# A change to a kernel

A Trainium2 kernel in raw Bass. Each change is traced through the code before it is run; then its result is given, and at the end why.

## The inputs

From the reference program:

~~~python
kernel_name = 'mk_gnn_preln_d4_gnn_r16_704b61'
~~~

The reference program's inputs, by name, type and shape:

~~~text
x: float32 [512, 512]
src: int32 [16384]
dst: int32 [16384]
edge_type_2: int32 [16384]
edge_weight: float32 [16384]
node_vec1: float32 [512, 1]
L0_gnn_W_gcn: float32 [2, 512, 512]
L0_gnn_b_gcn: float32 [2, 512]
L0_gnn_W_mlp: float32 [2, 512, 512]
L0_gnn_b_mlp: float32 [2, 512]
L1_gnn_f_w1: float32 [64, 16]
L1_gnn_f_b1: float32 [16]
L1_gnn_f_w2: float32 [16, 16]
L1_gnn_f_b2: float32 [16]
L1_gnn_s1_w: float32 [4, 16, 512]
L1_gnn_s1_b: float32 [4, 512]
L1_gnn_b1_w: float32 [4, 16, 512]
L1_gnn_b1_b: float32 [4, 512]
L1_gnn_wq: float32 [4, 512, 512]
L1_gnn_bq: float32 [4, 512]
L1_gnn_wk: float32 [4, 512, 512]
L1_gnn_bk: float32 [4, 512]
L1_gnn_wv: float32 [4, 512, 512]
L1_gnn_bv: float32 [4, 512]
L1_gnn_wo: float32 [4, 512, 512]
L1_gnn_bo: float32 [4, 512]
L1_gnn_s2_w: float32 [4, 16, 512]
L1_gnn_s2_b: float32 [4, 512]
L1_gnn_b2_w: float32 [4, 16, 512]
L1_gnn_b2_b: float32 [4, 512]
L1_gnn_m_w1: float32 [4, 512, 512]
L1_gnn_m_b1: float32 [4, 512]
L1_gnn_m_w2: float32 [4, 512, 512]
L1_gnn_m_b2: float32 [4, 512]
L2_gnn_W: float32 [512, 512]
L2_gnn_b: float32 [512]
L2_gnn_diffusion_weights: float32 [4]
L3_gnn_basis1: float32 [30, 512, 512]
L3_gnn_att1: float32 [2, 30]
L3_gnn_gate_w1: float32 [2, 512, 1]
L3_gnn_root1: float32 [512, 512]
L3_gnn_bias1: float32 [512]
L3_gnn_basis2: float32 [30, 512, 512]
L3_gnn_att2: float32 [2, 30]
L3_gnn_gate_w2: float32 [2, 512, 1]
L3_gnn_root2: float32 [512, 512]
L3_gnn_bias2: float32 [512]
~~~

## The kernel

This version passes the check below. Parts that the changes do not touch are left out, as marked.

~~~python
from contextlib import ExitStack
import concourse.bass as bass
from concourse import mybir
ALU = mybir.AluOpType
ACT = mybir.ActivationFunctionType
AX = mybir.AxisListType
F32 = mybir.dt.float32
F32R = mybir.dt.float32r
I32 = mybir.dt.int32
I16 = mybir.dt.int16
U8 = mybir.dt.uint8
P = 128
NODES = 512
D = 512
NT = NODES // P
KT = D // P
EDGES = 16384
ET = EDGES // P
BODY = 4
TURNS = ET // BODY
SLOTS = 2 * BODY
HALF = P // 2
HALVES = NODES // HALF
# ... lines 24 to 32 left out
VECS = 6
# ... lines 34 to 36 left out
BLOCKS = 4
# ... lines 38 to 58 left out
RING = 7
# ... lines 60 to 68 left out
class Tiles:
    def __init__(self, names, base, banks=None):
        self.at = {n: j for j, n in enumerate(names)}
        self.base, self.n, self.banks = base, len(names), banks
        self.end = base + len(names)
    def bank(self, name):
        return self.banks[name] if self.banks else self.at[name] % RING
def l1_order(last, first=False):
    ln = lambda s, t: [("S" + s, t), ("B" + s, t)]
# ... lines 78 to 82 left out
        o = [("Ta", 1)] + ln("a", 2) + ln("a", 3) + [("v", 0), ("v", 1), ("Ta", 2), ("Ta", 3), ("v", 2)]
    o += [("q", 0), ("k", 0), ("v", 3)] + scores(0) + [("q", 1), ("k", 1)]
    for h in range(1, HEADS):
        o += PT(h - 1) + scores(h) + [("PV", h - 1)]
        if h + 1 < HEADS:
            o += [("q", h + 1), ("k", h + 1)]
    o += PT(HEADS - 1) + [("PV", HEADS - 1)]
    o += [("o", 0), ("o", 1)] + ln("b", 0) + ln("b", 1) + [("o", 2), ("Tb", 0), ("Tb", 1), ("o", 3)] + ln("b", 2) + ln("b", 3)
    o += [("Tb", 2), ("Tb", 3)]
    o += [("M", m) for m in range(KT)] + [("X", 0), ("X", 1)]
    if last:
        return o + [("X", 2), ("X", 3)]
    return o + ln("a", 0) + [("X", 2)] + ln("a", 1) + [("Ta", 0), ("X", 3)]
def program(nc, x_d, src_d, dst_d, type_d, w_d, noise_d, l0, l1, l2, l3, out_d, mix_d, ct_d, x_s):
    top = ExitStack()
    with top:
        def sb(name, shape, dt=F32, ctx=top):
            return ctx.enter_context(nc.sbuf_tensor(name, shape, dt))
# ... lines 101 to 107 stand in the diff
        n0 = Tiles(n0_names, pre.end)
        n0.banks = {n: (j + 4) % RING for n, j in n0.at.items()}
        turned = n0.n + 4
        order1 = l1_order(False)
        n1 = Tiles(order1, n0.end)
        n1.banks = {n: (j + turned) % RING for n, j in n1.at.items()}
        n1_first = Tiles(l1_order(False, True), n0.end)
        n1_first.banks = {n: (j + turned) % RING for n, j in n1_first.at.items()}
        assert n1.n % RING == 0 and n1_first.n == n1.n
        PER = n1.n
        n1_last = Tiles(l1_order(True), n1.base + (BLOCKS - 1) * PER)
# ... lines 119 to 128 stand in the diff
        HI_AHEAD = e
        HI1 = e + 1
        with_high = lambda order: {n: j for j, n in enumerate(n for n in order if n[0] in ("Ta", "v", "q", "k", "PT", "PV", "Tb", "M"))}
        hi1, hi1_first, hi1_last = with_high(order1), with_high(n1_first.at), with_high(n1_last.at)
        PERH = len(hi1)
        hi2, e = highs([n for n in n2.at if n[0] == "T" or n[1] < STEPS], HI1 + (BLOCKS - 1) * PERH + len(hi1_last))
        hi3, e = highs([n for n in n3.at if n[0] in ("T", "Z") or (n[0] == "R" and n[1] == 0)], e)
        sb("ahead_of_rows", [P, 32])
        x = sb("x", [P, NT, D])
        mask = sb("mask", [P, NT, NODES])
        xn0 = mask
        adj = sb("adj", [P, NT, NODES], U8)
        ident = sb("ident", [P, P])
        ones = sb("ones", [P, P])
        sel = sb("sel", [P, 7, P], F32R)
        stk = sb("stk", [P, NODES], F32R)
        bias_rows = sb("bias_rows", [P, D], F32R)
# ... lines 146 to 149 left out
        half = sb("half", [P, NT])
# ... lines 151 to 178 left out
        wh = [sb(f"wh{s}", [P, KT, D], F32R) for s in range(3)]
# ... lines 180 to 182 left out
        wl = [sb(f"wl{s}", [P, KT, D], F32R) for s in range(3)]
# ... lines 184 to 189 left out
        Araw = sb("Araw", [P, NT, NODES], ctx=unsplit)
# ... lines 191 to 243 left out
        hb_h = [sb(f"hb_h{i}", [P, NT, D], F32R, ctx=ec) for i in range(2)]
        hb_l = [sb("hb_l0", [P, NT, D], F32R, ctx=ec)]
        hb_l.append(sb("hb_l1", [P, NT, D], F32R, ctx=ec))
# ... lines 247 to 252 left out
        slope = sb("slope", [P, 2, D], ctx=ec)
        ln_c = sb("ln_c", [P, NT, NODES], ctx=ec)
        both = sb("both", [P, NT, NODES], ctx=ec)
# ... lines 256 to 295 left out
        ring = top.enter_context(nc.psum_tensor("ring", [P, RING, 512], F32))
# ... lines 297 to 307 left out
        tile_ready = sem("tile_ready")
        tile_taken = sem("tile_taken")
# ... lines 310 to 345 left out
        weight_hi = sem("weight_hi")
        weight_lo = sem("weight_lo")
# ... lines 348 to 383 left out
        slot = lambda w: (w + 2) % 3
        def last_use(w):
            if w < W1:
                return n0.base + n0.at[(("V", 3), ("Y", 3), ("U", 3), ("H", 1, 3))[w]]
            if w < W2:
                i, j = divmod(w - W1, 6)
                T = n1_last if i == BLOCKS - 1 else n1 if i else n1_first
                return n1.base + i * PER + T.at[(("v", "q", "k", "o", "M", "X")[j], 3)]
            if w == W2:
                return n2.base + n2.at[("A", 0, 3)]
# ... lines 394 to 417 left out
        def _(sp):
# ... lines 419 to 441 left out
            for j, name in enumerate(COLUMN_BIASES):
                at = (VECS + j * BLOCKS) * KT
                small(vec_rows[at:at + BLOCKS * KT, :], l1[name].rearrange("i (k p) -> (i k) p", p=P))
            vecs = [l0["b_mlp"][0:1], l0["b_mlp"][1:2]]
# ... lines 446 to 456 left out
            def load_cond(b, n, ready):
                if ready is not None:
                    sp.wait_ge(cond_ready, ready)
# ... lines 460 to 485 left out
            for g in range(GROUPS, EARLY_SETS * GROUPS):
                if g < PASS_GROUPS:
# ... lines 488 to 490 left out
                    elif g == PASS_GROUPS - 1:
                        for w in range(3):
                            sp.dma_start(wraw[slot(w)][:], weight_source(w)).then_inc(weight_loaded[slot(w)], 16)
# ... lines 494 to 508 left out
            def block_loads(i, nxt, last):
# ... lines 510 to 514 left out
                if i == 0:
                    sp.wait_ge(tile_taken, n0.base + n0.at[("H", 1, NT - 1)] + 1)
# ... lines 517 to 526 left out
                if last:
                    sp.wait_ge(tile_taken, n1.base + i * PER + n1.at[("PT", HEADS - 1, NT - 1)] + 1)
# ... lines 529 to 538 left out
            sp.wait_ge(tile_taken, n2.base)
# ... lines 540 to 547 left out
            for t in range(NT):
                sp.wait_ge(tile_taken, n3.base + n3.at[("R", 1, t)] + 1)
# ... lines 550 to 552 left out
        def _(pool):
# ... lines 554 to 559 left out
            for clear in (ident, ones, half, zero_l):
                v = clear[:].bitcast(F32) if clear is zero_l else clear[:]
                last = g.memset(v, 1.0 if clear is ones else -0.5 if clear is half else 0.0)
# ... lines 563 to 568 left out
            g.affine_select(out=ident[:], in_=ident[:], compare_op=ALU.not_equal, fill=1.0, base=0,
                            pattern=[[-1, P]], channel_multiplier=1).then_inc(const_ready, 1)
            g.affine_select(out=upto[:], in_=ones[:], compare_op=ALU.is_ge, fill=0.0, base=0,
# ... lines 572 to 586 left out
            for l in range(2):
                for r in range(2):
                    c = slice(0, WINDOW - STRIP // 2) if r == 0 else slice(WINDOW - STRIP // 2, WINDOW)
# ... lines 590 to 615 left out
            def low_part(w, s, ks):
                pool.wait_ge(weight_hi, w + 1)
                for k in ks:
                    last = g.tensor_tensor(wl[s][:, k, :], wraw[s][:, k, :], wh[s][:, k, :].bitcast(F32), ALU.subtract)
                if KT - 1 in ks:
                    last.then_inc(weight_lo, 1)
            def low_weight(w, s):
                low_part(w, s, range(KT))
            def inverse_root(n, t):
                pool.wait_ge(ln_var, n + 1)
                g.tensor_tensor(rstd[:, t:t + 1], ve[:, t:t + 1], half[:, 0:1], ALU.pow).then_inc(ln_rstd, 1)
# ... lines 627 to 634 left out
            low_weight(0, slot(0))
            low_weight(1, slot(1))
            pool.wait_ge(deg_step, 1)
            g.tensor_tensor(dg[:, 2, :], dg[:, 1, :], half[:], ALU.pow).then_inc(deg_pool, 1)
            pool.wait_ge(deg_step, 2 + 3 * NT)
            low_weight(2, slot(2))
            low_weight(3, slot(3))
            low_weight(W1, slot(W1))
            for j in range(NT):
                pool.wait_ge(tile_taken, n0.base + n0.at[("C", j)] + 1)
# ... lines 645 to 647 left out
                g.tensor_tensor(d, d, ident[:], ALU.add).then_inc(adj_step, 1)
# ... lines 649 to 654 left out
            low_part(W1 + 1, slot(W1 + 1), (0,))
            inverse_root(ENTRY_XL[2], 2)
            low_part(W1 + 1, slot(W1 + 1), (1,))
            inverse_root(ENTRY_XL[3], 3)
            low_part(W1 + 1, slot(W1 + 1), (2, 3))
            def block_lows(i, last):
                T = n1_last if last else n1 if i else n1_first
# ... lines 662 to 667 left out
                pool.wait_ge(tile_taken, b + T.at[("Ba", NT - 1) if i else ("v", NT - 1)] + 1)
# ... lines 669 to 676 left out
                for t in range(NT):
                    pool.wait_ge(tile_taken, b + T.at[("Bb", t)] + 1)
# ... lines 679 to 689 left out
            for w in (W3, W3 + 1):
                low_weight(w, slot(w))
            for t in range(NT):
                root_and_mean(INTO_L3 + t, t)
            low_weight(W3 + 2, slot(W3 + 2))
# ... lines 695 to 698 left out
            for w in range(W3 + 3, W3 + 6):
                low_weight(w, slot(w))
        @block.scalar
        def _(act):
# ... lines 703 to 707 left out
            def high_weight(s, turn_w):
                act.wait_ge(weight_loaded[s], turn_w * 16 + 16)
                a.activation(wh[s][:], wraw[s][:], ACT.Copy).then_inc(weight_hi, 1)
            def lw(w):
# ... lines 712 to 714 left out
                load_weight(slot(w), weight_source(w), last_use(w - 3) + 1 if w >= 3 else None)
            def hw(w):
                high_weight(slot(w), w // 3)
# ... lines 718 to 721 left out
            def bank(T, name):
                return ring[:, T.bank(name), :]
            def high(T, base, name, out, func=ACT.Copy, **kw):
                act.wait_ge(tile_ready, base + (T.at[name] + 1))
# ... lines 726 to 735 left out
            a.activation(ones_r[:], ones[:], ACT.Copy).then_inc(ones_ready, 1)
# ... lines 737 to 739 left out
            act.wait_ge(tile_ready, pre.base + pre.at["tab"] + 1)
            a.activation(vals[:, :, 1].bitcast(F32R), ring[:, pre.bank("tab"), 3 * P:4 * P], ACT.Copy).then_inc(whi_ready, 1)
# ... lines 742 to 752 left out
            def source_tiles(s, n, turn):
                counts = [ACT_OF[0] + 1] + [b - a for a, b in zip(ACT_OF, ACT_OF[1:])]
                at = lambda u: bass.ds(turn * BODY + u, 1)
                distance(s + ACT_OF[0], n + ACT_OF[0], at(ACT_OF[0]), counts[0])
                for k, u in enumerate(ACT_OF):
                    if k + 1 < len(ACT_OF):
                        distance(s + ACT_OF[k + 1], n + ACT_OF[k + 1], at(ACT_OF[k + 1]), counts[k + 1])
                    same_source(s + u, n + u, counts[k])
            def evict(m, r):
                c = slice(r * HALF, (r + 1) * HALF)
                a.activation(Araw[c, m, :], ring[HALF:P, 2 * r:2 * r + 1, :], ACT.Copy).then_inc(half_act, 1)
                a.activation(CT[1][c, m, :], ring[0:HALF, 2 * r + 1:2 * r + 2, :], ACT.Copy).then_inc(half_act, 1)
# ... lines 765 to 792 left out
            with act.If(count > SURE):
                with act.Fori(SURE // WORD, NEXT // WORD) as k:
                    later_units(k, count)
            with act.If(count > NEXT):
                with act.Fori(NEXT // WORD, WORDS) as k:
                    with act.If(count > k * WORD):
                        later_units(k, count)
            hw(0)
            with act.If(act.snap(held, min_val=0, max_val=1) > 0):
                act.wait_ge(half_ready, HALVES - 1)
                evict(slice(NT - 1, NT), 0)
            act.wait_ge(half_ready, HALVES)
            evict(slice(NT - 1, NT), 1)
            def layer_rows(t):
                act.wait_ge(ln_xn, t + 1)
                a.activation(xn0[:, t, :], x[:, t, :], ACT.Relu, bias=nmean[:, t:t + 1], scale=rstd[:, t:t + 1]).then_inc(h0_hi, 1)
            def layer_turned(t):
                high(n0, n0.base, ("T", t), hb_h[0][:, :, t * P:(t + 1) * P])
# ... lines 811 to 818 stand in the diff
            hw(1)
            take_set(NT)
            act.wait_ge(emb_step, 4)
            a.activation(rnd[:], noise[:], ACT.Sin, scale=TURN).then_inc(emb_act, 1)
            hw(2)
            for m in range(KT):
                high(n0, n0.base, ("V", m), hb_h[1][:, m, :])
            lw(3)
            act.wait_ge(tile_taken, n0.base + n0.at["z1"] + 1)
            a.activation(sil[0][:], sil[1][:], ACT.Exp, scale=-1.0).then_inc(emb_act, 1)
            for m in range(NT):
                act.wait_ge(deg_step, 7 + m)
                a.activation(An_h[:, m, :], Araw[:, m, :], ACT.Copy).then_inc(deg_act, 1)
            for t in range(NT):
                high(n0, n0.base, ("Y", t), hb_h[0][:, t, :])
            lw(4)
            hw(3)
            def log_counts(j):
# ... lines 837 to 841 left out
            def leak(l, t):
                act.wait_ge(tile_ready, n0.base + n0.at[("H", l, t)] + 1)
                if t >= 2 or l:
                    act.wait_ge(leaky_ready, 4 * l + t - 1)
                a.activation(slope[:, t % 2, :], bank(n0, ("H", l, t)), ACT.Copy, scale=0.01).then_inc(slope_ready, 1)
            for t in range(NT):
                leak(0, t)
                act.wait_ge(leaky_ready, t + 1)
                a.activation(hb_h[1][:, t, :], hv[:, t % 2, :], ACT.Copy).then_inc(hi_ready, 1)
            take_set(NT + 1)
            hw(4)
            for m in range(KT):
                high(n0, n0.base, ("G", m), hb_h[0][:, m, :])
            log_counts(0)
            log_counts(1)
            for m in range(KT):
                high(n0, n0.base, ("U", m), hb_h[1][:, m, :], ACT.Identity, bias=layer_bias[:, m:m + 1])
# ... lines 859 to 876 left out
            def block_highs(i, last, first=False):
                T = n1_last if last else n1_first if first else n1
# ... lines 879 to 888 left out
                def after(name):
                    return b + (T.at[name] + 1)
# ... lines 891 to 987 left out
            layer_in(n2, y2, y2T_h, 2 * NT)
            lw(W3 + 1)
            for t in range(NT):
                high(n2, n2.base, ("A", 0, t), cur_h[:, 0, t, :])
            lw(W3 + 2)
            take_set(SETS - 2)
            for k in range(1, STEPS):
                hw(W3 + k - 1)
                for t in range(NT):
                    high(n2, n2.base, ("A", k, t), cur_h[:, k % 2, t, :], ACT.Identity, scale=rinv[:, t:t + 1])
            hw(W3 + 2)
            layer_in(n3, y3, hT_h[0], 3 * NT)
# ... lines 1000 to 1003 left out
            for l in range(2):
                act.wait_ge(tile_ready, n3.base + n3.at[("g", l)] + 1)
                a.activation(gate_e[:], ring[0:2, n3.bank(("g", l)), :], ACT.Exp, scale=-1.0).then_inc(gate_exp, 1)
                act.drain().then_inc(tile_taken, 1)
                act.wait_ge(gate_step, 2 * l + 2)
                for r in range(2):
                    for t in range(NT):
                        high(n3, n3.base, ("Z", l, r, t), Z_h[:, r, t, :], ACT.Identity,
# ... lines 1012 to 1014 left out
                if l == 0:
                    hw(W3 + 3)
                    for m in range(KT):
                        high(n3, n3.base, ("R", 0, m), hT_h[1][:, m, :], ACT.Relu)
# ... lines 1019 to 1023 left out
        def _(dve):
# ... lines 1025 to 1027 left out
            def bank(T, name):
                return ring[:, T.bank(name), :]
            def ready(T, base, name):
                dve.wait_ge(tile_ready, base + (T.at[name] + 1))
            def taken(T, base, name):
                dve.wait_ge(tile_taken, base + (T.at[name] + 1))
# ... lines 1034 to 1085 left out
            ready(pre, pre.base, "tab")
# ... lines 1087 to 1092 left out
            ready(pre, pre.base, "flag")
# ... lines 1094 to 1098 left out
            ready(pre, pre.base, "rank")
# ... lines 1100 to 1103 left out
            for c in range(2):
                v.tensor_scalar(unit_at[:, c, :], iota[:, 0:UNITS], unit_rank[:, c:c + 1], f(unit_hit[:, c + 1:c + 2]), ALU.is_equal, ALU.mult)
                if c == 0:
                    taken(pre, pre.base, "rank")
# ... lines 1108 to 1111 left out
            ready(pre, pre.base, "words")
# ... lines 1113 to 1115 left out
            def selectors():
# ... lines 1117 to 1123 left out
                ready(n0, n0.base, "vecs")
                gates = bank(n0, "vecs")[:, 0:4 * KT].rearrange("p (l r k) -> p l k r", l=2, r=2)
                bias = bank(n0, "vecs")[:, 4 * KT:5 * KT].unsqueeze(2).broadcast_to([P, KT, 2])
# ... lines 1127 to 1129 left out
                v.tensor_copy(layer_bias[:], bank(n0, "vecs")[:, 5 * KT:6 * KT])
                v.tensor_copy(bias_columns[:], bank(n0, "vecs")[:, VECS * KT:VEC_ROWS].rearrange("p (j n) -> p j n", j=len(COLUMN_BIASES)))
# ... lines 1132 to 1134 left out
                taken(n0, n0.base, "vecs")
                dve.drain().then_inc(sel_step, 1)
            def bias_of_rows():
                ready(n0, n0.base, "c0")
                v.tensor_tensor(bias_raw[0:4, :], bias_raw[0:4, :], bank(n0, "c0")[0:4, :], ALU.add).then_inc(tile_taken, 1)
                taken(n0, n0.base, "c0")
# ... lines 1141 to 1153 left out
            def silu_argument():
                ready(n0, n0.base, "z1")
                v.tensor_scalar(sil[1][:], bank(n0, "z1")[0:COND, :], fb1[:], None, ALU.add).then_inc(tile_taken, 1)
# ... lines 1157 to 1163 left out
            def stack_conditioning():
                xn_c = selv[:, 0, 0:NT, :].rearrange("p a b -> p (a b)")
                ready(n0, n0.base, "z2")
                v.tensor_scalar(xn_c, bank(n0, "z2"), cb[:], None, ALU.add).then_inc(tile_taken, 1)
                taken(n0, n0.base, "z2")
# ... lines 1169 to 1181 left out
            def destination(half, s, e):
                at = iota[:, bass.ds(half * HALF, HALF)]
                out = ohd[:, s, :, :].rearrange("p a (b d) -> p (a b) d", b=2)
                return v.scalar_tensor_tensor(out, at.unsqueeze(1).broadcast_to([P, 4, HALF]), dstT[:, e],
                                              vals[:, e, :].rearrange("p a b -> p (a b)").unsqueeze(2).broadcast_to([P, 4, HALF]),
                                              ALU.is_equal, ALU.mult)
            def evict(m, r, done):
                c = slice(r * HALF, (r + 1) * HALF)
                v.tensor_copy(Csum[c, m, :], ring[0:HALF, 2 * r:2 * r + 1, :]).then_inc(half_dve, 1)
                dve.wait_ge(half_act, done * EVICTS + 1)
                v.tensor_tensor(Araw[c, m, :], ring[HALF:P, 2 * r + 1:2 * r + 2, :], Araw[c, m, :], ALU.add).then_inc(half_dve, 1)
            def unit(i, j, word):
# ... lines 1194 to 1197 left out
                half = dve.snap(half_no, min_val=0, max_val=HALVES - 1)
                for u in range(BODY):
# ... lines 1200 to 1202 left out
                    ins = destination(half, s, e)
# ... lines 1204 to 1233 left out
                    with dve.If(count > k * WORD):
                        later_units(k, count)
            dve.drain().then_inc(marks_made, 1)
            dve.wait_ge(x_loaded, 16)
            norm_stats(x[:, 0, :], 0, 0)
            norm_stats(x[:, 1, :], 1, 1)
            with dve.If(dve.snap(held, min_val=0, max_val=1) > 0):
                dve.wait_ge(half_ready, HALVES - 1)
                evict(slice(NT - 1, NT), 0, HALVES - 1)
            dve.wait_ge(half_ready, HALVES)
            evict(slice(NT - 1, NT), 1, HALVES)
            norm_stats(x[:, 2, :], 2, 2)
            norm_stats(x[:, 3, :], 3, 3)
            def low_of(name, out, hi):
                low(n0, n0.base, name, hi0[name], out, hi)
            for t in range(NT):
                c = slice(t * P, (t + 1) * P)
# ... lines 1251 to 1256 stand in the diff
            v.tensor_scalar(dg[:, 1, :], dg[:, 0, :], 1e-37, None, ALU.max).then_inc(deg_step, 1)
            dve.wait_ge(deg_pool, 1)
            v.scalar_tensor_tensor(dg[:, 3, :], dg[:, 0, :], 0.0, dg[:, 2, :], ALU.is_gt, ALU.mult).then_inc(deg_step, 1)
# ... lines 1260 to 1266 stand in the diff
            taken(n0, n0.base, "dinv")
            for m in range(NT):
                v.scalar_tensor_tensor(Araw[:, m, :], Araw[:, m, :], dg[:, 3, m:m + 1], D2[:], ALU.mult, ALU.mult).then_inc(deg_step, 1)
            silu_argument()
            bias_of_rows()
            for m in range(NT):
                dve.wait_ge(deg_act, m + 1)
                v.tensor_tensor(An_l[:, m, :], Araw[:, m, :], f(An_h[:, m, :]), ALU.subtract).then_inc(deg_step, 1)
            for t in range(2):
                low_of(("Y", t), hb_l[0][:, t, :], hb_h[0][:, t, :])
            silu()
            for t in range(2, NT):
                low_of(("Y", t), hb_l[0][:, t, :], hb_h[0][:, t, :])
            def counts(j):
                ready(n0, n0.base, ("C", j))
                C = bank(n0, ("C", j))
                v.tensor_scalar(mask[:, j, :], C, 0.0, NOEDGE, ALU.is_equal, ALU.mult).then_inc(cnt_step, 1)
# ... lines 1284 to 1286 left out
            def leaky(l, t):
                dve.wait_ge(slope_ready, 4 * l + t + 1)
                v.tensor_tensor(hv[:, t % 2, :], bank(n0, ("H", l, t)), slope[:, t % 2, :], ALU.max).then_inc(leaky_ready, 1)
                dve.wait_ge(leaky_ready, 4 * l + t + 1)
            for t in range(NT):
                leaky(0, t)
                dve.wait_ge(hi_ready, hi0[("H", 0, t)] + 1)
                v.tensor_tensor(hb_l[1][:, t, :], hv[:, t % 2, :], f(hb_h[1][:, t, :]), ALU.subtract).then_inc(tile_taken, 1)
# ... lines 1295 to 1297 left out
            for m in range(KT):
                low_of(("G", m), hb_l[0][:, m, :], hb_h[0][:, m, :])
# ... lines 1300 to 1302 left out
            for m in range(KT):
                low(n0, n0.base, ("U", m), hi0[("U", m)], hb_l[1][:, m, :], hb_h[1][:, m, :], func=ALU.add, scalar=layer_bias[:, m:m + 1])
# ... lines 1305 to 1320 left out
            def conditioned(T, b, s, t, n):
                dve.wait_ge(ln_mv, n + 1)
                ready(T, b, ("S" + s, t))
                v.scalar_tensor_tensor(yp[:, t, :], xl[:, t, :], mv[:, t, 0:1], bank(T, ("S" + s, t)), ALU.subtract,
                                       ALU.mult).then_inc(tile_taken, 1)
                dve.wait_ge(ln_rstd, n + 1)
                taken(T, b, ("S" + s, t))
                ready(T, b, ("B" + s, t))
                v.scalar_tensor_tensor(yp[:, t, :], yp[:, t, :], rstd[:, t:t + 1], bank(T, ("B" + s, t)), ALU.mult,
# ... lines 1330 to 1333 left out
            def first_layer_stats(t):
                taken(n0, n0.base, ("H", 1, t))
# ... lines 1336 to 1350 left out
            def attention_block(i, last, first=False):
                T = n1_last if last else n1_first if first else n1
# ... lines 1353 to 1359 left out
                def stats_of(n, name, t):
                    taken(T, b, (name, t))
                    norm_stats(xl[:, t, :], t, n)
                def transposed(s, t):
                    c = slice(t * P, (t + 1) * P)
# ... lines 1365 to 1367 left out
                def residual(name, t):
                    dve.wait_ge(row_biased, i * 2 * NT + (NT if name == "X" else 0) + t + 1)
                    ready(T, b, (name, t))
# ... lines 1371 to 1375 left out
                def masked(h):
                    if h == 1:
                        dve.wait_ge(x_stored, 16)
                    for j in range(NT):
                        ready(T, b, ("s", h, j))
# ... lines 1381 to 1471 left out
                for t in range(NT):
# ... lines 1473 to 1479 left out
                    else:
                        taken(T, b, ("X", t))
# ... lines 1482 to 1488 left out
            for t in range(NT):
                c = slice(t * P, (t + 1) * P)
                low(n2, n2.base, ("T", t), hi2[("T", t)], y2T_l[:, :, c], y2T_h[:, :, c])
            v.tensor_copy(adj_r[:], adj[:]).then_inc(l2_step, 1)
            for k in range(STEPS):
                for t in range(NT):
                    name = ("A", k, t)
                    dve.wait_ge(hi_ready, hi2[name] + 1)
                    if k == 0:
                        v.tensor_tensor(cur_l[:, 0, t, :], bank(n2, name), f(cur_h[:, 0, t, :]), ALU.subtract).then_inc(cur_ready, 1)
                        v.tensor_scalar(acc2[:, t, :], bank(n2, name), dw[:, 0:1], None, ALU.mult).then_inc(tile_taken, 1)
                    else:
                        v.scalar_tensor_tensor(cur_l[:, k % 2, t, :], bank(n2, name), rinv[:, t:t + 1], f(cur_h[:, k % 2, t, :]),
                                               ALU.mult, ALU.subtract).then_inc(cur_ready, 1)
                        taken(n2, n2.base, ("A", k - 1, t))
                        v.scalar_tensor_tensor(acc2[:, t, :], bank(n2, name), rdw[:, k - 1, t:t + 1], acc2[:, t, :], ALU.mult, ALU.add
                                               ).then_inc(tile_taken, 1)
            for t in range(NT):
                name = ("A", STEPS, t)
                ready(n2, n2.base, name)
                taken(n2, n2.base, ("A", STEPS - 1, t))
                v.scalar_tensor_tensor(acc2[:, t, :], bank(n2, name), rdw[:, STEPS - 1, t:t + 1], acc2[:, t, :], ALU.mult, ALU.add
                                       ).then_inc(tile_taken, 1)
                taken(n2, n2.base, name)
# ... lines 1513 to 1515 left out
            for t in range(NT):
                c = slice(t * P, (t + 1) * P)
                low(n3, n3.base, ("T", t), hi3[("T", t)], hT_l[0][:, :, c], hT_h[0][:, :, c])
# ... lines 1519 to 1521 left out
            for l in range(2):
# ... lines 1523 to 1527 left out
                for r in range(2):
                    for t in range(NT):
                        name = ("Z", l, r, t)
                        low(n3, n3.base, name, hi3[name], Z_l[:, r, t, :], Z_h[:, r, t, :], func=ALU.mult,
                            scalar=gate[:, 2 * t + r:2 * t + r + 1])
                for t in range(NT):
                    name = ("R", l, t)
                    if l == 0:
                        low(n3, n3.base, name, hi3[name], hT_l[1][:, t, :], hT_h[1][:, t, :], func=ALU.max, scalar=0.0)
                    else:
                        dve.wait_ge(end_biased, t + 1)
                        ready(n3, n3.base, name)
                        v.tensor_tensor(x[:, t, :], x[:, t, :], bank(n3, name), ALU.add).then_inc(tile_taken, 1)
        @block.tensor
        def _(pe):
            te = nc.tensor
            def begin(T, base, name):
                j = T.at[name]
                if j >= RING or T is not n0:
                    pe.wait_ge(tile_taken, base + (j - RING + 1))
                elif j == 0:
                    pe.wait_ge(tile_taken, base)
                return ring[:, T.bank(name), :]
            def taken(T, base, name):
                pe.wait_ge(tile_taken, base + (T.at[name] + 1))
            def multiply(out, pairs):
                for n, (l, r) in enumerate(pairs):
                    last = te.matmul(out, l, r, start=n == 0, stop=n == len(pairs) - 1)
                return last
            def three(lh, ll, rh, rl):
                return [(lh, rh), (lh, rl), (ll, rh)]
            def cols(ap, k, m):
                return ap[:, k, m * P:(m + 1) * P]
# ... lines 1561 to 1564 left out
            def transposes(out, ins):
                for n, ap in enumerate(ins):
                    last = te.transpose(out[:, n * P:(n + 1) * P], ap, ident[:])
                return last
            def mix_group(t, k):
# ... lines 1570 to 1574 left out
                for c in range(STRIPS):
                    ins = te.matmul(mix_ps[c * STRIP:(c + 1) * STRIP, :],
# ... lines 1577 to 1580 left out
            def mix_groups(count):
                for t, k in early[:count]:
                    mix_group(t, k)
                del early[:count]
# ... lines 1585 to 1587 left out
            transposes(ring[:, pre.bank("tab"), :], [efl[:, 0, :], efl[:, 1, :], efl[:, 2, :], ewt[:]]).then_inc(tile_ready, 1)
            pe.wait_ge(unit_step, 2)
            pe.wait_ge(ones_ready, 1)
            out = ring[:, pre.bank("flag"), :]
            pe.wait_ge(table_ready, 6)
            for c in range(2):
                of = slice(c * (HALVES // 2), (c + 1) * (HALVES // 2))
                te.matmul(out[:, 2 * c:2 * c + 2], turn_hit[:, of, :].rearrange("p m q -> p (m q)"), ones_r[:, 0:2], start=True, stop=True)
            pe.wait_ge(table_ready, 7)
            for c in range(2):
                of = slice(c * (HALVES // 2), (c + 1) * (HALVES // 2))
                last = te.matmul(out[:, 2 * c + 4:2 * c + 6], half_hit[:, of, :].rearrange("p m q -> p (m q)"), ones_r[:, 0:2], start=True, stop=True)
            last.then_inc(tile_ready, 1)
            taken(pre, pre.base, "flag")
            out = ring[:, pre.bank("rank"), :]
            te.matmul(out[:, 0:2], upto[:], unit_hit[:, 1:3], start=True, stop=False)
            te.matmul(out[:, 0:2], ones_r[:], unit_hit[:, 0:2], start=False, stop=True)
            te.matmul(out[:, 2:4], upto_half[:], unit_hit[:, 1:3], start=True, stop=True).then_inc(tile_ready, 1)
            out = ring[0:1, pre.bank("words"), :]
            for c in range(2):
                te.matmul(out[:, WORDS:WORDS + 2], unit_hit[:, c + 1:c + 2], ones_r[:, 0:2], start=c == 0, stop=c == 1)
            pe.wait_ge(unit_step, 6)
            for c in range(2):
                for j in range(WORD):
                    last = te.matmul(out[:, 0:WORDS], unit_codes[:, c, j:j + 1], unit_at[:, c, j:UNITS:WORD], start=c + j == 0, stop=c == 1 and j == WORD - 1)
# ... lines 1613 to 1617 left out
            def zero(at, start):
                return te.matmul(ring[:, at, :], zero_l[:], zeros, start=start, stop=not start)
            def unit(i, j, word):
# ... lines 1621 to 1632 left out
                half = pe.snap(half_no, min_val=0, max_val=HALVES - 1)
                banks = [bass.ds(pe.snap((half & 1) * 2 + b), 1) for b in range(2)]
                for u in range(BODY):
# ... lines 1636 to 1639 left out
                    for b in range(2):
                        last = te.matmul(ring[:, banks[b], :], ohd[:, s, b, :], ohs[:, s, :], start=False, stop=False)
# ... lines 1642 to 1649 left out
            def mix_in_units(m, k):
# ... lines 1651 to 1653 left out
                for c in range(STRIPS):
                    ins = te.matmul(mix_ps[c * STRIP:(c + 1) * STRIP, :],
# ... lines 1656 to 1670 left out
            for k in range(SURE // WORD, NEXT // WORD):
                later_units(k, count)
                if k == SURE // WORD:
                    mix_groups(1)
# ... lines 1675 to 1679 left out
                last = zero(2 + b, False)
            last.then_inc(half_ready, 1)
            mix_groups(2)
            pe.wait_ge(half_act, EVICTS * HALVES)
            pe.wait_ge(half_dve, EVICTS * HALVES)
            B = n0.base
            def counts(j):
                transposes(begin(n0, B, ("C", j)), [cols(Csum, m, j) for m in range(NT)]).then_inc(tile_ready, 1)
            def product(lh, ll, k, m, rh, rl):
                return three(cols(lh, k, m), cols(ll, k, m), rh[:, k, :], rl[:, k, :])
            def tile0_by_rows(name, bias, lh, ll, m, rh, rl, source):
                out = begin(n0, B, name)
                if bias is not None:
                    te.matmul(out, bias[0], bias[1], start=True, stop=False)
                for k in range(KT):
                    if m == 0:
                        taken(n0, B, source(k))
# ... lines 1697 to 1728 stand in the diff
                last = te.matmul(out[:, j * P:(j + 1) * P], ones[:], diag[:, j, :], start=True, stop=True)
            last.then_inc(tile_ready, 1)
            pe.wait_ge(emb_act, 1)
            te.matmul(begin(n0, B, "z1")[0:COND, :], fw1[:], rnd[:], start=True, stop=True).then_inc(tile_ready, 1)
            mix_groups(2)
            s = slot(1)
            pe.wait_ge(weight_lo, 2)
            pe.wait_ge(sel_step, 8)
            out = begin(n0, B, "c0")[0:4, :]
            for k in range(KT):
                te.matmul(out, bg[:, k, :], wh[s][:, k, :], start=k == 0, stop=False)
                last = te.matmul(out, bg[:, k, :], wl[s][:, k, :], start=False, stop=k == KT - 1)
            last.then_inc(tile_ready, 1)
            for t in range(NT):
                tile0_by_rows(("Y", t), None, hb_h[1], hb_l[1], t, wh[s], wl[s], lambda k: ("V", k))
            mix_groups(2)
            pe.wait_ge(deg_step, 2 + 3 * NT)
            pe.wait_ge(sel_step, 10)
            for t in range(NT):
                tile0_by_rows(("H", 0, t), bias_to_rows(0, bias_rows), An_h, An_l, t, hb_h[0], hb_l[0], lambda k: ("Y", k))
            pe.wait_ge(emb_step, 7)
            te.matmul(begin(n0, B, "z2"), fw2[:], sil[0][:], start=True, stop=True).then_inc(tile_ready, 1)
            outs = []
            for m in range(KT):
                outs.append(begin(n0, B, ("G", m)))
                for k in range(KT - 1):
                    if m == 0:
                        taken(n0, B, ("H", 0, k))
                    for n, (l, r) in enumerate(product(hb_h[1], hb_l[1], k, m, An_h, An_l)):
                        te.matmul(outs[m], l, r, start=k + n == 0, stop=False)
            taken(n0, B, ("H", 0, NT - 1))
            for m in range(KT):
                for n, (l, r) in enumerate(product(hb_h[1], hb_l[1], KT - 1, m, An_h, An_l)):
                    last = te.matmul(outs[m], l, r, start=False, stop=n == 2)
# ... lines 1763 to 1765 left out
            s = slot(2)
            pe.wait_ge(weight_lo, 3)
            for m in range(KT):
                tile0_by_rows(("U", m), None, wh[s], wl[s], m, hb_h[0], hb_l[0], lambda k: ("G", k))
                if m + 2 < NT:
                    counts(m + 2)
            s = slot(3)
            mix_groups(2)
            assert not early
            def condition(T, b, s, t, ready):
                pe.wait_ge(cond_ready, ready)
                n = "ab".index(s)
                for j, kind in enumerate("SB"):
                    multiply(begin(T, b, (kind + s, t)), [(stk[:, t * P:(t + 1) * P], cond[:, 2 * n + j, :])]).then_inc(tile_ready, 1)
            def transpose_rows(T, b, s, t):
                taken(T, b, ("B" + s, t))
                transposes(begin(T, b, ("T" + s, t)), [cols(yp, t, k) for k in range(KT)]).then_inc(tile_ready, 1)
            pe.wait_ge(weight_lo, 4)
            for t in range(NT):
                if t == NT - 1:
                    pe.wait_ge(emb_step, 9)
                    condition(n0, B, "a", 0, 1)
                tile0_by_rows(("H", 1, t), bias_to_rows(3, bias_rows), hb_h[1], hb_l[1], t, wh[s], wl[s], lambda k: ("U", k))
            transpose_rows(n0, B, "a", 0)
            condition(n0, B, "a", 1, 1)
            mix_group(EARLY_SETS, 2)
            def attention_block(i, last, mixed_ahead=0):
                T = n1_last if last else n1 if i else n1_first
                b = i * PER + n1.base
                def weight(j):
                    pe.wait_ge(weight_lo, i * 6 + (W1 + j + 1))
                    return wh[j % 3], wl[j % 3]
                def done(name):
                    taken(T, b, name)
                def tile(name, pairs):
                    multiply(begin(T, b, name), pairs).then_inc(tile_ready, 1)
                def part(out, pairs, first=False, last=False):
                    for n, (l, r) in enumerate(pairs):
                        ins = te.matmul(out, l, r, start=first and n == 0, stop=last and n == len(pairs) - 1)
                    return ins
                def columns_product(name, m, w, rh, rl):
                    tile((name, m), [p for k in range(KT) for p in
                         three(cols(w[0], k, m), cols(w[1], k, m), rh[:, k, :], rl[:, k, :])])
                def value_pairs(t, w):
                    return [p for k in range(KT) for p in three(cols(yT_h, k, t), cols(yT_l, k, t), w[0][:, k, :], w[1][:, k, :])]
                def value_rows(t, w):
                    if t:
                        done(("Ta", t))
                    part(begin(T, b, ("v", t)), value_pairs(t, w)[:-1], first=True)
# ... lines 1815 to 1819 left out
                def query_key(h):
# ... lines 1821 to 1824 left out
                    out = begin(T, b, ("k", 0))
                    pe.wait_ge(weight_hi, i * 6 + (W1 + 3))
                    part(out, [p for k in range(KT) for p in three(cols(wk[0], k, 0), cols(wk[1], k, 0), yT_h[:, k, :], yT_l[:, k, :])[:2]], first=True)
                    weight(2)
                    part(out, [(cols(wk[1], k, 0), yT_h[:, k, :]) for k in range(KT)], last=True).then_inc(tile_ready, 1)
# ... lines 1830 to 1833 left out
                def probs_T(h):
                    for m in range(NT):
                        if m == 0:
                            pe.wait_ge(probs_ready, i * 16 + (4 * h + 4))
                        out = begin(T, b, ("PT", h, m))
                        transposes(out, [cols(probs_of[h % 2], j, m) for j in range(NT)]).then_inc(tile_ready, 1)
                def mean_value(h):
                    out = begin(T, b, ("PV", h))
                    for m in range(NT):
                        done(("PT", h, m))
                        last = part(out, three(cols(vm_h, m, h), cols(vm_l, m, h), PT_h[:, m, :], PT_l[:, m, :]),
                                    first=m == 0, last=m == NT - 1)
                    last.then_inc(tile_ready, 1)
                def hidden(m, half, w):
                    out = begin(T, b, ("M", m)) if half == 0 else bank_of(("M", m))
                    c = slice(half * NODES // 2, (half + 1) * NODES // 2)
                    pairs = [(cond[:, 2, m * P:(m + 1) * P], sel[:, 2:3, :].broadcast_to([P, NT // 2, P]))]
                    pairs += [p for k in range(KT) for p in three(cols(w[0], k, m), cols(w[1], k, m), yT_h[:, k, c], yT_l[:, k, c])]
                    ins = part(out[:, c], pairs, first=True, last=True)
                    if half:
                        ins.then_inc(tile_ready, 1)
                def bank_of(name):
                    return ring[:, T.bank(name), :]
# ... lines 1857 to 1861 left out
                def first_rows():
                    begin(T, b, ("Ta", 1))
                    transposes(bank_of(("Ta", 1)), [cols(yp, 1, k) for k in range(KT)]).then_inc(tile_ready, 1)
                w = weight(0)
                if i == 0:
                    taken(n0, n0.base, ("Ta", 0))
                    value_rows(0, w)
                    taken(n0, n0.base, ("Ba", 1))
# ... lines 1870 to 1893 left out
                wq, wk = weight(1), (wh[2], wl[2])
# ... lines 1895 to 1907 left out
                head = lambda t, h: three(cols(oT_h, h, t), cols(oT_l, h, t), w[0][:, h, :], w[1][:, h, :])
                outs = {}
                for t in range(2):
                    outs[t] = begin(T, b, ("o", t))
# ... lines 1912 to 1925 left out
                outs[3] = begin(T, b, ("o", 3))
# ... lines 1927 to 1945 left out
                for t in range(NT):
                    out = begin(T, b, ("X", t))
                    for k in range(KT):
                        if t == 0:
                            done(("M", k))
                        end = part(out, three(cols(vm_h, k, t), cols(vm_l, k, t), w[0][:, k, :], w[1][:, k, :]), first=k == 0, last=k == KT - 1)
# ... lines 1952 to 1960 left out
            B = n2.base
            mix_group(SETS - 2, 0)
            mix_group(SETS - 2, 1)
            def high_rows(out, h, t, w, bias=None):
                if bias is not None:
                    te.matmul(out, bias[0], bias[1], start=True, stop=False)
                for k in range(KT):
                    te.matmul(out, cols(h, k, t), wh[w][:, k, :], start=bias is None and k == 0, stop=False)
                    te.matmul(out, cols(h, k, t), wl[w][:, k, :], start=False, stop=False)
            def low_rows(out, hl, t, w):
                for k in range(KT):
                    last = te.matmul(out, cols(hl, k, t), wh[w][:, k, :], start=False, stop=k == KT - 1)
                return last
            s = slot(W2)
            firsts = {}
            def input_rows(t):
                pe.wait_ge(y_ready, t + 1)
                transposes(begin(n2, B, ("T", t)), [cols(y2, t, k) for k in range(KT)]).then_inc(tile_ready, 1)
            def step_highs(t):
                firsts[t] = begin(n2, B, ("A", 0, t))
                pe.wait_ge(hi_ready, hi2[("T", t)] + 1)
                high_rows(firsts[t], y2T_h, t, s, bias_to_rows(4, bias_rows))
            def step_lows(t):
                taken(n2, B, ("T", t))
# ... lines 1985 to 1987 left out
            pe.wait_ge(weight_lo, W2 + 1)
# ... lines 1989 to 2012 left out
            B = n3.base
# ... lines 2014 to 2018 left out
            for t in range(NT):
                pe.wait_ge(y_ready, NT + t + 1)
                transposes(begin(n3, B, ("T", t)), [cols(y3, t, k) for k in range(KT)]).then_inc(tile_ready, 1)
                if t:
                    pe.wait_ge(weight_lo, W3 + 1)
                    relation_highs(t - 1)
            for l in range(2):
# ... lines 2026 to 2035 left out
                for r in range(2):
                    w = W3 + 3 * l + r
                    pe.wait_ge(weight_lo, w + 1)
                    for t in range(NT):
                        if l == 0 and r == 0 and t in ahead_rows:
                            low_rows(ahead_rows[t], hl, t, slot(w)).then_inc(tile_ready, 1)
                        else:
                            multiply(begin(n3, B, ("Z", l, r, t)), [p for k in range(KT) for p in
                                     three(cols(h, k, t), cols(hl, k, t), wh[slot(w)][:, k, :], wl[slot(w)][:, k, :])]).then_inc(tile_ready, 1)
# ... lines 2045 to 2051 left out
                pe.wait_ge(weight_lo, w + 1)
# ... lines 2053 to 2106 left out
~~~

## The check

Each version is built for the chip and then run in the instruction-level simulator with its race detector on. The run must end, and the outputs must be finite and agree with the reference within bounds. A version can fail by a data race, a semaphore race, a deadlock, NaN or inf, wrong values, a read of memory that it has not written, or a refusal by the build. The simulator fills memory that was never written with NaN and refuses most reads of bytes that still belong to an earlier tile. The race detector takes semaphore waits and drains, with what follows from them, as order. Queue order serves between TensorE's matmuls and transposes, except in the row-tile case below; on another engine it does not order a compute instruction's write after an earlier compute instruction's read, whatever the distance. It also counts as data races, when nothing orders them, two engines on one PSUM bank and 32-partition quadrant, reads included; two matmuls from different row tiles of one tiling mode into one bank and quadrant; and two Pool instructions in which different Q7 cores both read or both write the same 16 partitions, the cores being counted from each operand's start partition. A wait on an engine's compute instruction covers its earlier compute instructions. Most reads of SBUF or PSUM bytes last written under another tensor's name are refused, padding included.

## Change 1, to the kernel above

~~~diff
--- before.py
+++ after.py
@@ -101,7 +101,8 @@
         def sem(name):
             return top.enter_context(nc.semaphore(name))
         pre = Tiles(["tab", "flag", "rank", "words"], 0, {"tab": 4, "flag": 5, "rank": 6, "words": 5})
-        n0_names = ([("T", t) for t in range(4)] + ["vecs", "deg"] + [("V", m) for m in range(4)] + ["dinv", "z1", "c0"]
+        n0_names = ([("T", t) for t in range(4)] + ["vecs", "degr"] + [("V", m) for m in range(2)] + ["deg"]
+                   + [("V", m) for m in range(2, 4)] + ["dinv", "z1", "c0"]
                    + [("Y", t) for t in range(4)] + [("H", 0, t) for t in range(4)] + ["z2"] + [("G", t) for t in range(4)]
                    + [("C", 0), ("C", 1), ("U", 0), ("C", 2), ("U", 1), ("C", 3), ("U", 2), ("U", 3)]
                    + [("H", 1, t) for t in range(3)] + [("Sa", 0), ("Ba", 0), ("H", 1, 3), ("Ta", 0), ("Sa", 1), ("Ba", 1)])
@@ -119,10 +120,12 @@
         n1_last.banks = {n: (j + turned) % RING for n, j in n1_last.at.items()}
         n2 = Tiles([("T", t) for t in range(4)] + [("A", k, t) for k in range(STEPS + 1) for t in range(4)],
                    n1_last.end)
+        blocks_turned = turned + n1_last.n
+        n2.banks = {n: (j + blocks_turned) % RING for n, j in n2.at.items()}
         n3 = Tiles([("T", t) for t in range(4)]
                    + [n for l in range(2) for n in [("g", l)] + [("Z", l, r, t) for r in range(2) for t in range(4)]
                       + [("R", l, t) for t in range(4)]], n2.end)
-        n3.banks = {n: (j + n2.n) % RING for n, j in n3.at.items()}
+        n3.banks = {n: (j + blocks_turned + n2.n) % RING for n, j in n3.at.items()}
         def highs(names, base):
             return {n: base + j for j, n in enumerate(names)}, base + len(names)
         hi0, e = highs([n for n in n0.at if n[0] in ("T", "V", "Y", "G", "U") or n[:2] == ("H", 0)], 0)
@@ -811,8 +814,8 @@
             layer_rows(0)
             layer_rows(1)
             layer_turned(0)
+            layer_turned(1)
             layer_rows(2)
-            layer_turned(1)
             layer_rows(3)
             layer_turned(2)
             layer_turned(3)
@@ -1251,6 +1254,11 @@
                 low_of(("T", t), hb_l[0][:, :, c], hb_h[0][:, :, c])
             angles()
             selectors()
+            degrees = slope[0:2, 0, :]
+            ready(n0, n0.base, "degr")
+            v.tensor_copy(degrees, bank(n0, "degr")[0:2, :]).then_inc(tile_taken, 1)
+            for m in range(2):
+                low_of(("V", m), hb_l[1][:, m, :], hb_h[1][:, m, :])
             ready(n0, n0.base, "deg")
             v.tensor_copy(dg[:, 0, :], bank(n0, "deg")[:, 0:2 * NT:2]).then_inc(tile_taken, 1)
             taken(n0, n0.base, "deg")
@@ -1260,7 +1268,7 @@
             dve.wait_ge(deg_step, 2)
             for j in range(NT):
                 v.tensor_scalar(diag[:, j, :], ident[:], dg[:, 3, j:j + 1], None, ALU.mult).then_inc(deg_step, 1)
-            for m in range(KT):
+            for m in range(2, KT):
                 low_of(("V", m), hb_l[1][:, m, :], hb_h[1][:, m, :])
             ready(n0, n0.base, "dinv")
             v.tensor_copy(D2[:], bank(n0, "dinv")).then_inc(tile_taken, 1)
@@ -1697,32 +1705,51 @@
                     for n, (l, r) in enumerate(product(lh, ll, k, m, rh, rl)):
                         last = te.matmul(out, l, r, start=bias is None and k + n == 0, stop=k == KT - 1 and n == 2)
                 last.then_inc(tile_ready, 1)
-            for t in range(NT):
+            def input_turned(t):
                 pe.wait_ge(h0_hi, t + 1)
                 transposes(begin(n0, B, ("T", t)), [cols(xn0, t, k) for k in range(KT)]).then_inc(tile_ready, 1)
+            s = slot(0)
+            first_outs = {}
+            def first_highs(m, half):
+                c = slice(half * NODES // 2, (half + 1) * NODES // 2)
+                if half == 0:
+                    first_outs[m] = begin(n0, B, ("V", m))
+                for k in range(KT):
+                    te.matmul(first_outs[m][:, c], cols(wh[s], k, m), hb_h[0][:, k, c], start=half + k == 0, stop=False)
+                    te.matmul(first_outs[m][:, c], cols(wh[s], k, m), hb_l[0][:, k, c], start=False, stop=False)
+            def first_lows(m):
+                for k in range(KT):
+                    last = te.matmul(first_outs[m], cols(wl[s], k, m), hb_h[0][:, k, :], start=False, stop=k == KT - 1)
+                last.then_inc(tile_ready, 1)
+            input_turned(0)
+            input_turned(1)
+            mix_groups(1)
+            input_turned(2)
+            pe.wait_ge(weight_hi, 1)
+            taken(n0, B, ("T", 1))
+            first_highs(0, 0)
+            input_turned(3)
+            first_highs(1, 0)
             pe.wait_ge(small_loaded, 16 * SMALL)
             te.transpose(begin(n0, B, "vecs")[:, 0:VEC_ROWS], vec_rows[:], ident[0:VEC_ROWS, 0:VEC_ROWS]).then_inc(tile_ready, 1)
-            mix_groups(1)
-            s = slot(0)
-            pe.wait_ge(weight_hi, 1)
+            first_highs(2, 0)
+            first_highs(3, 0)
+            taken(n0, B, ("T", NT - 1))
+            for m in range(KT):
+                first_highs(m, 1)
             pe.wait_ge(half_act, EVICTS * (HALVES + 1))
             pe.wait_ge(half_dve, EVICTS * (HALVES + 1))
-            taken(n0, B, ("T", NT - 1))
-            for m in range(KT):
-                out = begin(n0, B, ("V", m))
-                for k in range(KT):
-                    te.matmul(out, cols(wh[s], k, m), hb_h[0][:, k, :], start=k == 0, stop=False)
-                    te.matmul(out, cols(wh[s], k, m), hb_l[0][:, k, :], start=False, stop=False)
+            multiply(begin(n0, B, "degr")[0:2, :], [(ones[:, 0:2], Araw[:, m, :]) for m in range(NT)]).then_inc(tile_ready, 1)
+            pe.wait_ge(weight_lo, 1)
+            for m in range(2):
+                first_lows(m)
+            taken(n0, B, "degr")
             out = begin(n0, B, "deg")
             for j in range(NT):
-                last = multiply(out[:, 2 * j:2 * j + 2], [(cols(Araw, m, j), ones[:, 0:2]) for m in range(NT)])
+                last = te.transpose(out[:, 2 * j:2 * j + 2], slope[0:2, 0, j * P:(j + 1) * P], ident[0:2, 0:2])
             last.then_inc(tile_ready, 1)
-            pe.wait_ge(weight_lo, 1)
-            for m in range(KT):
-                out = ring[:, n0.bank(("V", m)), :]
-                for k in range(KT):
-                    last = te.matmul(out, cols(wl[s], k, m), hb_h[0][:, k, :], start=False, stop=k == KT - 1)
-                last.then_inc(tile_ready, 1)
+            for m in range(2, KT):
+                first_lows(m)
             pe.wait_ge(deg_step, 2 + NT)
             out = begin(n0, B, "dinv")
             for j in range(NT):
~~~

### Trace

1. The diff, hunk by hunk.
 - Names: `"degr"` is added to `n0_names` and `"deg"` moves between `("V",1)` and `("V",2)`, so n0 gains one tile.
 - `n2.banks` and `n3.banks` are now offset by `blocks_turned`.
 - ACT: `layer_turned(1)` moves ahead of `layer_rows(2)`.
 - DVE: `degr` is copied to `slope[0:2, 0, :]`; the lows of V0 and V1 move before `deg`.
 - DVE: the later V loop becomes `range(2, KT)`.
 - PE: V is split into column halves and lows, `mix_groups(1)` moves earlier, the `degr` product is new, and `deg` is now four transposes of `slope`.

2. Tile numbers and banks, `(j + 4) % 7`. T0..T3 are j 0..3, banks 4,5,6,0. vecs is 4, bank 1; degr 5, bank 2; V0 6, bank 3; V1 7, bank 4; deg 8, bank 5; V2 9, bank 6; V3 10, bank 0; dinv 11, bank 1; z1 12, bank 2; c0 13, bank 3. Counting on, Y, H0, z2 and G take 14..26, the C/U run 27..34, and the tail 35..43, so `n0.n` is 44 where it was 43. `turned` is 48. The last n0 tile has bank 47 % 7 = 5 and n1 starts at 48 % 7 = 6, so the ring continues.

3. Does the ring continue into n2? `PER % 7 == 0` is asserted, so the last block starts at `turned` modulo 7, and n2 starts at `turned + n1_last.n`, which is `blocks_turned`. The old default bank needed 47 + n1_last.n to be 0 modulo 7; one more tile breaks that, which the new offset absorbs. n3 adds `n2.n`. `begin` waits for tile j-7, which holds the same bank throughout. The printed readers of n2 and n3 go through `bank`, so they move together. This closes.

4. Order of `tile_ready`, one increment per tile. PE issues T0, T1, T2, T3, vecs, degr, lows of V0 and V1, deg, lows of V2 and V3, dinv. This is the name order, although V0 and V1 begin before T3 or vecs are signalled; `first_highs` has no increment. DVE raises `tile_taken` in T0..3, vecs (`selectors`), degr, V0, V1, deg, V2, V3, dinv. That matches as well. hi0 keeps T0..3, V0..3, because neither degr nor deg is in it.

5. Is V0's bank 3 free? The final half accumulates in banks 2 and 3, and `begin` for j = 6 has no wait. The wait `half_act, EVICTS * (HALVES + 1)` now follows `first_highs(0, 0)`, so the older guard is gone for V0. What precedes it is `taken(n0, B, ("T", 1))`. That increment is DVE's low of T1, queued behind `evict(slice(NT - 1, NT), 1, HALVES)`, whose DVE reads are of banks 2 and 3. The ACT reads of banks 2 and 3 lie in ACT's `evict(..., 1)`, queued before `layer_turned(1)`. DVE's low subtracts `hb_h[0]` and takes `hi0[name]` as an argument; its wait body is left out, but the high part must exist first. A wait on an engine's compute instruction covers its earlier compute instructions, so PE is behind both evictions. degr (bank 2) still comes after the full half waits. The suspicion closes.

6. The other early begins. V1 waits for base + 1, T0 taken, the owner of bank 4. V2 waits base + 3 (T2, bank 6). V3 waits base + 4 (T3, bank 0). deg waits base + 2 (T1, bank 5), and `taken degr` is stronger.

7. Operands of the halves. With half 0, c = 0:256; the lows of T0 and T1 are complete by the wait for T1, and their highs precede those lows. `weight_hi >= 1` covers `wh[slot(0)]`. With half 1, c = 256:512, after T3 is taken.

8. PSUM bits of the halves. Only half 0, k = 0 has `start`. The Trainium skill's PSUM page says that such a matmul clears the bits of the whole 2 KiB bank over the quadrants written, and that a later matmul without it overwrites where the bit is clear. M is 128, so all quadrants are cleared. Half 1's first product for columns 256:512 overwrites; the following seven add. The interleaved groups of V0..V3 lie in four banks. `first_lows` adds over all 512 columns and stops. The sum is the old set of products, each once.

9. `degr`. `ones[:, 0:2]` is [128, 2] stationary and `Araw[:, m, :]` [128, 512] moving, both F32, giving [2, 512], one bank. Row 0 is the sum over all p and m of column c. The old deg computed the same column sum with the operands exchanged. Araw is complete by the half waits.

10. `slope` as scratch. DVE waits for degr ready, copies 2 x 512 fp32, and raises `tile_taken`; PE waits for it before reading `slope[0:2, 0, j * P:(j + 1) * P]`. The bytes read are last written under `slope`. Each transpose takes [2, 128] with `ident[0:2, 0:2]` to [128, 2]; all four use row tile 0, and vecs already uses that form. For j = 0 columns 0:2 result, for j = 3 columns 6:8, and DVE reads `0:2 * NT:2`, all written. ACT's `leak(0, 0)` later overwrites the region after waiting for H0 ready, which PE signals after these transposes.

11. Do slope's bytes overlap something live this early? It shares `ec` with `hb_h` and `hb_l`, already written in this phase. The exact overlay is left out. Edge-phase accesses of PE, DVE and ACT precede the wait for degr, through T3's chain. What remains is an unseen neighbour, not a printed conflict.

12. Deadlock. ACT's `layer_turned(1)` needs T1, which PE issues before `input_turned(2)` waits for `h0_hi` 3. PE's first wait for T1 taken follows T2's issue and needs only ACT's T1 high and DVE's low. DVE's V0 low needs ACT past `hw(1)`, `take_set(NT)`, `emb_step` 4 and `hw(2)`: `angles()` precedes on DVE, and the weights come from loads. V0's lows need `weight_lo` 1, from Pool's first `low_weight`. PE's `taken degr` needs DVE's copy, which needs only degr ready. Pool's `deg_step` 1 wait follows `low_weight(1)` and does not block V0. No cycle appears.

13. `mix_groups(1)` now precedes T2. If that group needed an ACT event after T3 it would block; its body is left out. The group count is unchanged, and the next printed `take_set(NT)` follows, so an earlier issue serves it.

14. Weighing. `deg_step` counts are unchanged: the degr copy does not raise it. The riskiest access is V0 in bank 3 before the half waits; `taken(n0, B, ("T", 1))` closes it through both evicting engines. The hidden residue is slope's overlay and the moved mix group. A pass is forecast.

Verdict before the run: it passes the check (chance of passing: 80 in 100).

### Result

The version passed the check. It also gave the right result on a Trainium2 chip.

## Why change 1 passed

A near version failed with a data race:

~~~text
PsumBankConflict: PSUM bank conflict (core 0): DVE READ(ring) and the earlier PE WRITE(ring) both use PSUM bank 0, partitions 0-31, and nothing orders them: the earlier instruction is PE instruction #3192 and engine DVE is only synchronized with PE instructions through #3180.
Prior Instruction I-12643 :  PE Matmult out=[dt.float32@ring_set+384:[[3584, 128], [1, 128]]] in=[dt.float32@ident_set:[[128, 128], [1, 128]], dt.float32@y2_set+384:[[2048, 128], [1, 128]]] start_tensor_calc=True stop_tensor_calc=True is_transpose=True tile_size=(128, 128) tile_position=(0, 0)  update:S[tile_ready]++1
[cut]
~~~

From that version to this one:

~~~diff
--- before.py
+++ after.py
@@ -121,8 +121,10 @@
         n2 = Tiles([("T", t) for t in range(4)] + [("A", k, t) for k in range(STEPS + 1) for t in range(4)],
                    n1_last.end)
+        blocks_turned = turned + n1_last.n
+        n2.banks = {n: (j + blocks_turned) % RING for n, j in n2.at.items()}
         n3 = Tiles([("T", t) for t in range(4)]
                    + [n for l in range(2) for n in [("g", l)] + [("Z", l, r, t) for r in range(2) for t in range(4)]
                       + [("R", l, t) for t in range(4)]], n2.end)
-        n3.banks = {n: (j + n2.n) % RING for n, j in n3.at.items()}
+        n3.banks = {n: (j + blocks_turned + n2.n) % RING for n, j in n3.at.items()}
         def highs(names, base):
             return {n: base + j for j, n in enumerate(names)}, base + len(names)
~~~

Adding `"degr"` makes n0 44 tiles, so `turned` goes from 47 to 48. Blocks follow through `(j + turned) % RING`, but n2 used its default bank, `at % RING`, starting at bank 0. By `l1_order`, the last block lacks five of the final seven tiles of a `PER`-long block (it keeps `("X", 2)` and `("X", 3)`), and `PER` is a multiple of 7, so its length is 2 modulo 7. Before, 47 + 2 = 49 made bank 0 right; now 48 + 2 = 50 makes it bank 1. The line that keeps it right is `n2.banks = {n: (j + blocks_turned) % RING ...}`, with n3 offset likewise.

The near version lacks it. Its message shows a PE transpose of `y2_set+384` into `ring_set+384`: the fourth piece of n2's `("T", 0)`, in bank 0. By the count, `("X", 3)` of the last block also lies in bank 0. The DVE read is likely its residual read; the message names only `ring`. `begin` waits `base + (j - RING + 1)`, which covers the tile seven back, not the previous one. With the offset, seven back is the same bank's previous owner.

The deciding rule, in the check and in the Trainium skill's PSUM page, is that two engines must not share a bank and quadrant at once; the wait distance comes from the code.

The trace in hindsight. The forecast was right. Step 3 decided it: "one more tile breaks that, which the new offset absorbs" is exactly what the near run shows, and its modulus recounts as 47 + 2 = 49 before, 50 now. Steps 2, 5, 6 and 8 recount correctly. Steps 5 and 12 lean on the unprinted body of `low`, step 11 on the unprinted overlay under `slope`, and step 13 on the unprinted `mix_group` body. The pass settles the doubts of steps 11 and 13 for the simulator, and the chip run gave right results.

To carry over. When a tile is added to a rotating PSUM ring, recompute the first bank of every later tile list modulo the ring length; a list with a default or fixed bank start breaks a wait that assumes the owner is exactly one ring length back.
